# A change to a kernel

A Trainium2 kernel in raw Bass. Each change is traced through the code before it is run; then its result is given, and at the end why.

## The inputs

The reference program's inputs, by name, type and shape:

~~~text
L0_attn_x: float32 [4, 1024, 256]
L0_attn_norm1_w: float32 [256]
L0_attn_Wx: float32 [256, 256]
L0_attn_Wy: float32 [256, 256]
L0_attn_conv_w: float32 [4, 256]
L0_attn_conv_b: float32 [256]
L0_attn_Wi: float32 [256, 256]
L0_attn_Wa: float32 [256, 256]
L0_attn_lam: float32 [256]
L0_attn_Wo: float32 [256, 256]
L0_attn_norm2_w: float32 [256]
L0_attn_Wg: float32 [256, 1024]
L0_attn_Wu: float32 [256, 1024]
L0_attn_Wd: float32 [1024, 256]
L0_ffn_W1: float32 [256, 1024]
L0_ffn_b1: float32 [1024]
L0_ffn_W2: float32 [1024, 256]
L0_ffn_b2: float32 [256]
~~~

## The kernel

This version passes the check below. Parts that the changes do not touch are left out, as marked.

~~~python
from contextlib import ExitStack
import concourse.bass as bass
from concourse import mybir
FP32 = mybir.dt.float32
FP32R = mybir.dt.float32r
ACT = mybir.ActivationFunctionType
ALU = mybir.AluOpType
P = 128
T = 512
TT = T // P
TAPS = 4
LOOKBACK = TAPS - 1
RMS_EPS = 1e-6
# ... lines 14 to 16 left out
SLOTS = 2
LAG_UP = 10
LAG_DOWN = 11
DMA = 16
def griffin_mlp_kernel(nc, x, norm1_w, Wx, Wy, conv_w, conv_b, Wi, Wa, lam, Wo, norm2_w, Wg, Wu, Wd,
                       W1, b1, W2, b2, out):
    B, S, D = x.shape
    H = Wg.shape[1]
    KD = D // P
    KH = H // P
    PAIRS = TT // 2
    CHUNKS = B * S // T
    UNITS = CHUNKS * KH
    assert S == 2 * T and KD == 2 and 2 * D == T and KH == 8
    x_dram = x.rearrange("b s d -> (b s) d").rearrange("(c t p) d -> c p t d", t=TT, p=P)
    out_dram = out.rearrange("b s d -> (b s) d").rearrange("(c t p) d -> c p t d", t=2, p=P)
    ctx = ExitStack()
    with ctx:
        def sb(name, shape, dt=FP32):
            return ctx.enter_context(nc.sbuf_tensor(name, shape, dt))
        def sem(name):
            return ctx.enter_context(nc.semaphore(name))
        dram = {"x": Wx, "y": Wy, "a": Wa, "i": Wi, "o": Wo, "g": Wg, "u": Wu, "d": Wd, "1": W1, "2": W2}
        w_hi, w_lo = {}, {}
# ... lines 41 to 45 left out
        tT_hi = sb("tT_hi", [P, KD, T], FP32R)
        tT_lo = sb("tT_lo", [P, KD, T], FP32R)
        mT_hi = sb("mT_hi", [P, KD, T], FP32R)
        mT_lo = sb("mT_lo", [P, KD, T], FP32R)
# ... lines 50 to 56 left out
        uT_hi = sb("uT_hi", [P, KD, T], FP32R)
        uT_lo = sb("uT_lo", [P, KD, T], FP32R)
        xs = [sb(f"xs{i}", [P, TT, D]) for i in range(2)]
        h1 = [sb("h1_0", [P, TT, D])]
# ... lines 61 to 66 left out
        normed = sb("normed", [P, TT, D])
        xb = sb("xb", [P, KD, T])
        decay = sb("decay", [P, KD, T])
        inp = sb("inp", [P, KD, T])
# ... lines 71 to 82 left out
        NV = 16 + KH
        vec_rows = sb("vec_rows", [NV, P])
        vecs = sb("vecs", [P, NV])
        ident = sb("ident", [P, P])
        b2_rows = sb("b2_rows", [P, D])
        minus_half = sb("minus_half", [P, TT])
        half_c = sb("half_c", [P, KD])
        sp = sb("sp", [P, 5, KD])
        ss1 = sb("ss1", [P, TT])
        ss2 = sb("ss2", [P, TT])
        rstd1 = sb("rstd1", [P, TT])
        rstd2 = sb("rstd2", [P, TT])
# ... lines 95 to 97 left out
        xv = sb("xv", [P, KD, LOOKBACK + T])
        xtail = sb("xtail", [P, KD, LOOKBACK])
        h_last = sb("h_last", [P, KD])
        psum = [ctx.enter_context(nc.psum_tensor(f"psum{i}", [P, T], FP32)) for i in range(8)]
        GATE, UP, DOWN, SECOND, MIX = 0, 1, 2, 4, 6
# ... lines 103 to 108 left out
        def flat(tensor):
            return tensor[:, :, :].rearrange("p k n -> p (k n)")
        def pair_of(tile, q):
            return tile[:, 2 * q:2 * q + 2, :].rearrange("p t d -> p (t d)")
        def gate_bank(r):
# ... lines 114 to 119 stand in the diff
        b2_loaded = sem("b2_loaded")
        w_loaded = {n: sem(f"w_{n}_loaded") for n in dram}
# ... lines 122 to 126 left out
        vecs_transposed = sem("vecs_transposed")
        vecs_ready = sem("vecs_ready")
        lam_step = sem("lam_step")
# ... lines 130 to 135 stand in the diff
        rms1_rstd = sem("rms1_rstd")
        t_ready = sem("t_ready")
        tT_done = sem("tT_done")
        tT_hi_ready = sem("tT_hi_ready")
        tT_lo_ready = sem("tT_lo_ready")
# ... lines 141 to 143 left out
        xtail_saved = sem("xtail_saved")
        tap_done = sem("tap_done")
        taps_added = sem("taps_added")
        xb_hi_ready = sem("xb_hi_ready")
        xb_lo_ready = sem("xb_lo_ready")
        wa_done = sem("wa_done")
        wi_done = sem("wi_done")
        wy_done = sem("wy_done")
        tanh_a_ready = sem("tanh_a_ready")
        tanh_i_ready = sem("tanh_i_ready")
        a_ready = sem("a_ready")
        a_squared = sem("a_squared")
# ... lines 156 to 161 left out
        gy_ready = sem("gy_ready")
        hy_ready = sem("hy_ready")
        hy_hi_ready = sem("hy_hi_ready")
        hy_lo_ready = sem("hy_lo_ready")
        wo_done = sem("wo_done")
        h1_ready = sem("h1_ready")
        h1_squared = sem("h1_squared")
        rms2_ms = sem("rms2_ms")
        rms2_rstd = sem("rms2_rstd")
        u_ready = sem("u_ready")
        xh_ready = sem("xh_ready")
        uT_done = sem("uT_done")
        uT_hi_ready = sem("uT_hi_ready")
        uT_lo_ready = sem("uT_lo_ready")
# ... lines 176 to 202 left out
        def _(sync):
            def load_x(c):
# ... lines 205 to 210 stand in the diff
                               dram[n].rearrange("(k p) n -> p k n", p=P)).then_inc(w_loaded[n], DMA)
            def store_out(c):
                for q in range(PAIRS):
                    sync.wait_ge(out_ready, 4 * c + 2 * q + 2)
# ... lines 215 to 221 stand in the diff
                               src.rearrange("(k p) -> k p", p=P)).then_inc(vecs_loaded, DMA)
            sync.dma_start(vec_rows[VECS["cw"]:VECS["cw"] + TAPS * KD, :],
                           conv_w.rearrange("t (k p) -> (t k) p", p=P)).then_inc(vecs_loaded, DMA)
# ... lines 225 to 229 left out
            sync.dma_start(b2_rows[:, :], b2.partition_broadcast(P)).then_inc(b2_loaded, DMA)
# ... lines 231 to 237 left out
                store_out(c)
            for i in range(2):
# ... lines 240 to 252 stand in the diff
                nc.tensor.matmul(dst, hi, w_lo[n][:, k, :], start=False, stop=False, skip_group_check=True)
                return nc.tensor.matmul(dst, lo, w_hi[n][:, k, :], start=False, stop=stop, skip_group_check=True)
            def transposed(src, done):
                for f in range(KD):
                    for tt in range(TT):
# ... lines 258 to 263 stand in the diff
                return slice(tt * P, (tt + 1) * P)
            def split_done(*names):
                for n in names:
                    pe.wait_ge(hi_split[n], pieces[n])
                    pe.wait_ge(lo_split[n], pieces[n])
# ... lines 269 to 275 stand in the diff
            def mix_x(c):
# ... lines 277 to 282 stand in the diff
                    pe.wait_ge(x1T_lo_ready, 2 * (c - 2) + 2)
                for m in range(KD):
                    product(psum[bank + m][:, :], "a", m, mT_hi, mT_lo).then_inc(wa_done, 1)
            def mix_input(c, bank=MIX):
                for m in range(KD):
                    if bank == MIX:
                        pe.wait_ge(tanh_a_ready, 2 * c + m + 1)
                    product(psum[bank + m][:, :], "i", m, mT_hi, mT_lo).then_inc(wi_done, 1)
            def mix_y(c, bank=MIX):
                for m in range(KD):
                    if bank == MIX:
                        pe.wait_ge(tanh_i_ready, 2 * c + m + 1)
                    product(psum[bank + m][:, :], "y", m, tT_hi, tT_lo).then_inc(wy_done, 1)
            def mix_out(c, bank=MIX):
                pe.wait_ge(hy_lo_ready, 2 * c + 2)
                for tt in range(TT):
                    for k in range(KD):
                        last = product_by_tokens(half_bank(bank, tt), "o", k, mT_hi[:, k, toks(tt)],
                                                 mT_lo[:, k, toks(tt)], k == 0 and tt % 2 == 0, k == KD - 1)
                    if tt % 2:
# ... lines 303 to 310 stand in the diff
                if c + 2 < CHUNKS:
                    pe.wait_ge(tap_done, 2 * (c + 2) + 2)
                elif c + 1 < CHUNKS:
                    pe.wait_ge(uT_lo_ready, 2 * (c + 1) + 2)
# ... lines 315 to 317 left out
            def gate_up(r):
                c, m = divmod(r, KH)
# ... lines 320 to 329 stand in the diff
                    pe.wait_ge(hid_hi_ready, r - LAG_UP)
                product(up_bank(r)[:, :], "u", m, uT_hi, uT_lo).then_inc(up_done, 1)
            def down(r):
# ... lines 333 to 339 stand in the diff
                    last = product_by_tokens(half_bank(DOWN, tt), "d", m, gu_hi[:, r % SLOTS, toks(tt)],
                                             gu_lo[:, r % SLOTS, toks(tt)], m == 0 and tt % 2 == 0, m == KH - 1)
                last.then_inc(d_done, 1)
# ... lines 343 to 358 left out
            def mlp_down(w):
# ... lines 360 to 365 left out
                for tt in range(TT):
                    last = product_by_tokens(half_bank(second_bank(c), tt), "2", m, hid_hi[:, w % SLOTS, toks(tt)],
                                             hid_lo[:, w % SLOTS, toks(tt)], m == 0 and tt % 2 == 0, m == KH - 1)
                last.then_inc(e_done, 1)
            def units(r):
                return 0 <= r < UNITS
            def round_of(r):
# ... lines 373 to 390 stand in the diff
                    split_done("1", "2")
                if r == UNITS + 2:
                    mlp_down(r - LAG_DOWN)
                if units(r - LAG_UP):
# ... lines 395 to 397 left out
                if mixing and m == 0 and p >= 1:
                    mix_x(n)
                if m == 1 and 1 <= p <= CHUNKS:
# ... lines 401 to 450 stand in the diff
                    last = nc.scalar.activation(flat(decay)[:, tt * D:(tt + 1) * D], xs[c % 2][:, tt, :], ACT.Square,
                                                accum_out=ss1[:, tt:tt + 1])
                last.then_inc(x_squared, 1)
            def split_hi(dst, done, ready, c):
# ... lines 455 to 460 stand in the diff
                    act.wait_ge(hy_ready, 2 * c)
                nc.scalar.activation(xv[:, m, LOOKBACK:LOOKBACK + T], psum[MIX + m][:, :],
# ... lines 463 to 481 stand in the diff
                                         scale=0.5).then_inc(tanh_i_ready, 1)
            def exp_decay(c):
                for m in range(KD):
                    act.wait_ge(tanh_a_ready, 2 * c + m + 1)
                    nc.scalar.activation(decay[:, m, :], decay[:, m, :], ACT.Exp, bias=half_c[:, m:m + 1],
                                         scale=half_c[:, m:m + 1]).then_inc(a_ready, 1)
            def square_decay(c):
                act.wait_ge(xtail_saved, c + 1)
                for m in range(KD):
                    act.wait_ge(a_ready, 2 * c + m + 1)
                    nc.scalar.activation(xv[:, m, 0:T], decay[:, m, :], ACT.Square).then_inc(a_squared, 1)
            def gate_scale(c):
                for m in range(KD):
                    act.wait_ge(gate_room, 2 * c + m + 1)
                    nc.scalar.activation(xv[:, m, 0:T], xv[:, m, 0:T], ACT.Sqrt,
                                         scale=-0.25).then_inc(gate_ready, 1)
            def hy_hi(c):
                for m in range(KD):
                    act.wait_ge(hy_ready, 2 * c + m + 1)
                    nc.scalar.activation(mT_hi[:, m, :], gy[:, m, :], ACT.Copy).then_inc(hy_hi_ready, 1)
            def gelu_y(c, bank=MIX):
                if c >= 1:
                    act.wait_ge(hy_lo_ready, 2 * c)
                for m in range(KD):
                    act.wait_ge(wy_done, 2 * c + m + 1)
# ... lines 507 to 519 stand in the diff
                    act.wait_ge(gu_lo_ready, r - SLOTS + 1)
                nc.scalar.activation(gu_raw[:, r % SLOTS, :], gate_bank(r)[:, :],
                                     ACT.Gelu_apprx_tanh).then_inc(gelu_ready, 1)
            def relu(w):
                m = w % KH
                bank = psum[w % 2] if w + LAG_UP >= UNITS else psum[UP]
# ... lines 526 to 543 left out
            def units(r):
                return 0 <= r < UNITS
            def round_of(r):
                p, m = divmod(r, KH)
                n = p + 1
                mixing = n < CHUNKS
                if mixing and m == 1 and p >= 1:
# ... lines 551 to 574 stand in the diff
                    if m == 2:
                        xb_hi(n)
                    if m == 3:
                        tanh_decay(n)
# ... lines 579 to 590 left out
                if mixing:
                    if m == 0 and p >= 1:
                        conv_start(n, 0)
                    if m == 4 and p >= 1:
                        gate_scale(n)
                        act.preload_act_table(ACT.Gelu_apprx_tanh)
                    if m == 6 and n + 1 < CHUNKS:
                        square_x(n + 1)
            square_x(0)
            act.wait_ge(vecs_ready, 1)
            nc.scalar.activation(sp[:, 0, :], vecs[:, VECS["lam"]:VECS["lam"] + KD], ACT.Abs).then_inc(lam_abs, 1)
            act.wait_ge(lam_abs, 1)
            nc.scalar.activation(sp[:, 1, :], sp[:, 0, :], ACT.Exp, scale=-1.0).then_inc(lam_exp, 1)
            weight_hi("x", "n1")
            split_hi(tT_hi, tT_done, tT_hi_ready, 0)
            square_x(1)
            conv_start(0, 0)
            conv_start(0, 1)
# ... lines 609 to 615 stand in the diff
            exp_decay(0)
            square_decay(0)
# ... lines 618 to 624 stand in the diff
            gelu_y(1, bank=DOWN)
            square_h1(0)
            xb_hi(1)
            split_hi(uT_hi, uT_done, uT_hi_ready, 0)
            tanh_decay(1, bank=SECOND)
            tanh_input(1, bank=DOWN)
            act.wait_ge(lo_split["g"], pieces["g"])
            act.wait_ge(lo_split["u"], pieces["u"])
            for r in range(ROUNDS):
                round_of(r)
        @block.vector
        def _(dve):
            def split_lo(dst, hi, hi_ready, ready, c):
                for f in range(KD):
# ... lines 639 to 644 stand in the diff
                    dve.wait_ge(xhead_ready, c + 1)
# ... lines 646 to 665 stand in the diff
            def gated_input(c):
                for m in range(KD):
                    dve.wait_ge(tanh_i_ready, 2 * c + m + 1)
                    nc.vector.scalar_tensor_tensor(inp[:, m, :], inp[:, m, :], 1.0, xb[:, m, :], ALU.add,
                                                   ALU.mult).then_inc(ix_ready, 1)
            def scan_input(c, m):
                dve.wait_ge(gate_ready, 2 * c + m + 1)
                dve.wait_ge(ix_ready, 2 * c + m + 1)
                nc.vector.tensor_tensor(inp[:, m, :], inp[:, m, :], xv[:, m, 0:T], ALU.mult).then_inc(b_ready, 1)
            def scan(c, m):
                begins = c % 2 == 0
                if not begins:
                    dve.wait_ge(h_saved, 2 * c)
                dve.wait_ge(b_ready, 2 * c + m + 1)
                nc.vector.tensor_tensor_scan(xv[:, m, 0:T], decay[:, m, :], inp[:, m, :],
                                             0.0 if begins else h_last[:, m:m + 1],
                                             ALU.mult, ALU.add).then_inc(h_ready, 1)
# ... lines 683 to 694 left out
            def add_mix(c, q, bank=MIX):
                dve.wait_ge(wo_done, 2 * c + q + 1)
                nc.vector.tensor_tensor(pair_of(h1[c % 2], q), psum[bank + q][:, :], pair_of(xs[c % 2], q),
                                        ALU.add).then_inc(h1_ready, 1)
# ... lines 699 to 735 left out
            def gate_lo(r):
                dve.wait_ge(gu_hi_ready, r + 1)
                nc.vector.tensor_tensor(gu_lo[:, r % SLOTS, :], gu_raw[:, r % SLOTS, :],
                                        gu_hi[:, r % SLOTS, :].bitcast(FP32), ALU.subtract).then_inc(gu_lo_ready, 1)
# ... lines 740 to 743 left out
            def weight_lo(n, norm=None, ks=None):
                for k in range(pieces[n]) if ks is None else ks:
# ... lines 746 to 748 left out
                    if norm:
                        ins = nc.vector.scalar_tensor_tensor(dst, src, vec(norm, k), hi, ALU.mult, ALU.subtract)
                    else:
                        ins = nc.vector.tensor_tensor(dst, src, hi, ALU.subtract)
                    ins.then_inc(lo_split[n], 1)
            def units(r):
                return 0 <= r < UNITS
            def scan_both(c):
                for k in range(KD):
                    scan_input(c, k)
                for k in range(KD):
# ... lines 760 to 793 stand in the diff
                if m == 2 and first:
                    split_lo(x1T_lo, x1T_hi, x1T_hi_ready, x1T_lo_ready, f)
                if m == 2 and p == 1:
                    convolve(n, 2)
# ... lines 798 to 843 left out
            def lam_stepped(ins):
                nonlocal steps
# ... lines 846 to 855 stand in the diff
            lam_stepped(nc.vector.tensor_scalar(z, e, 2.0, None, ALU.add))
            lam_stepped(nc.vector.reciprocal(s, z))
# ... lines 858 to 893 stand in the diff
            for r in range(KH, UNITS + 2 * KH + 5):
# ... lines 895 to 912 stand in the diff
            def head(c):
                if c >= 1:
                    pool.wait_ge(hy_ready, 2 * c)
                if c % 2 == 0:
                    nc.gpsimd.memset(xv[:, :, 0:LOOKBACK], 0.0).then_inc(xhead_ready, 1)
                else:
                    pool.wait_ge(xtail_saved, c)
                    nc.gpsimd.tensor_copy(xv[:, :, 0:LOOKBACK], xtail[:, :, :]).then_inc(xhead_ready, 1)
            def tail(c):
                pool.wait_ge(xhead_ready, c + 1)
                pool.wait_ge(xraw_ready, 2 * c + 2)
# ... lines 924 to 931 stand in the diff
            def add_x_h1(c):
                pool.wait_ge(u_ready, 4 * c + 4)
                for q in range(PAIRS):
                    total = pair_of(h1[c % 2], q)
                    nc.gpsimd.tensor_tensor(total, total, pair_of(xs[c % 2], q), ALU.add).then_inc(xh_ready, 1)
# ... lines 937 to 956 left out
            def weight_hi(n, norm=None, ks=None):
                pool.wait_ge(w_loaded[n], DMA)
                for k in range(pieces[n]) if ks is None else ks:
                    nc.gpsimd.tensor_scalar(piece(flat(w_hi[n]), n, k), piece(raw_of[n], n, k),
                                            vec(norm, k) if norm else 1.0, 0.0,
                                            ALU.mult, ALU.add).then_inc(hi_split[n], 1)
            def round_of(r):
                p, m = divmod(r, KH)
                n, f, s = p + 1, p - 1, p - 2
                mixing, first, second = n < CHUNKS, 0 <= f < CHUNKS, 0 <= s < CHUNKS
                if mixing and p >= 1:
                    if m == 0:
                        head(n)
                    if m == 1:
# ... lines 971 to 976 stand in the diff
                if m == 3 and second:
                    for q in range(PAIRS):
# ... lines 979 to 981 left out
                if mixing:
# ... lines 983 to 986 left out
                    if m == 7:
                        if n + 1 < CHUNKS:
                            norm_t(n + 1)
                        add_x_h1(n)
            nc.gpsimd.memset(ident[:, :], 0.0).then_inc(ident_zero, 1)
            nc.gpsimd.memset(minus_half[:, :], -0.5)
# ... lines 993 to 1014 stand in the diff
                round_of(r)
# ... lines 1016 to 1037 left out
~~~

## The check

Each version is built for the chip and then run in the instruction-level simulator with its race detector on. The run must end, and the outputs must be finite and agree with the reference within bounds. A version can fail by a data race, a semaphore race, a deadlock, NaN or inf, wrong values, a read of memory that it has not written, or a refusal by the build. The simulator fills memory that was never written with NaN and refuses most reads of bytes that still belong to an earlier tile.

## Change 1, to the kernel above

~~~diff
--- before.py
+++ after.py
@@ -114,6 +114,14 @@
             return psum[SECOND] if r < KH and r % 2 else psum[GATE]
         def up_bank(r):
             return psum[SECOND + 1] if r < KH and r % 2 else psum[UP]
+        def squares_done(c):
+            return c + 2
+        def half(q):
+            return slice(q * (T // 2), (q + 1) * (T // 2))
+        def pair_bank(bank, q):
+            return psum[bank + q][:, :].rearrange("p (f t) -> p f t", f=KD)
+        def taps_done(c, step, m):
+            return m * LOOKBACK + step + 1 if c == 0 else 6 * c + step * KD + m + 1
         def second_bank(c):
             return DOWN if c == CHUNKS - 1 else SECOND
         vecs_loaded = sem("vecs_loaded")
@@ -130,6 +138,7 @@
         lam_abs = sem("lam_abs")
         lam_exp = sem("lam_exp")
         x_loaded = [sem(f"x_loaded{i}") for i in range(2)]
+        x0_loaded = [sem(f"x0_loaded{q}") for q in range(PAIRS)]
         out_stored = [sem(f"out_stored{i}") for i in range(2)]
         x_squared = sem("x_squared")
         rms1_ms = sem("rms1_ms")
@@ -205,6 +214,10 @@
                 sync.dma_start(xs[c % 2][:, :, :],
                                x_dram[c:c + 1, :, :, :].rearrange("c p t d -> (c p) t d")
                                ).then_inc(x_loaded[c % 2], DMA)
+            def load_first_x(q):
+                sync.dma_start(xs[0][:, 2 * q:2 * q + 2, :],
+                               x_dram[0:1, :, 2 * q:2 * q + 2, :].rearrange("c p t d -> (c p) t d")
+                               ).then_inc(x0_loaded[q], DMA)
             def load_w(n):
                 kt = dram[n].shape[0] // P
                 sync.dma_start(raw_of[n].rearrange("p (k n) -> p k n", k=kt),
@@ -215,7 +228,8 @@
                     at = c * PAIRS + q
                     sync.dma_start(out_dram[at:at + 1, :, :, :].rearrange("c p t d -> (c p) t d"),
                                    rows[c % 2][:, 2 * q:2 * q + 2, :]).then_inc(out_stored[c % 2], DMA)
-            load_x(0)
+            for q in range(PAIRS):
+                load_first_x(q)
             for src, name, n in ((norm1_w, "n1", KD), (conv_b, "cb", KD), (lam, "lam", KD),
                                  (norm2_w, "n2", KD), (b1, "b1", KH)):
                 sync.dma_start(vec_rows[VECS[name]:VECS[name] + n, :],
@@ -240,13 +254,14 @@
                 sync.wait_ge(out_stored[i], CHUNKS // 2 * PAIRS * DMA)
         @block.tensor
         def _(pe):
+            def product_step(dst, n, m, k, hi, lo):
+                cols = slice(m * P, (m + 1) * P)
+                nc.tensor.matmul(dst, w_hi[n][:, k, cols], hi[:, k, :], start=(k == 0), stop=False)
+                nc.tensor.matmul(dst, w_hi[n][:, k, cols], lo[:, k, :], start=False, stop=False)
+                return nc.tensor.matmul(dst, w_lo[n][:, k, cols], hi[:, k, :], start=False, stop=(k == KD - 1))
             def product(dst, n, m, hi, lo):
-                cols = slice(m * P, (m + 1) * P)
                 for k in range(KD):
-                    nc.tensor.matmul(dst, w_hi[n][:, k, cols], hi[:, k, :], start=(k == 0), stop=False)
-                    nc.tensor.matmul(dst, w_hi[n][:, k, cols], lo[:, k, :], start=False, stop=False)
-                    last = nc.tensor.matmul(dst, w_lo[n][:, k, cols], hi[:, k, :],
-                                            start=False, stop=(k == KD - 1))
+                    last = product_step(dst, n, m, k, hi, lo)
                 return last
             def product_by_tokens(dst, n, k, hi, lo, start, stop):
                 nc.tensor.matmul(dst, hi, w_hi[n][:, k, :], start=start, stop=False, skip_group_check=True)
@@ -258,6 +273,15 @@
                         last = nc.tensor.transpose(psum[MIX + f][:, tt * P:(tt + 1) * P],
                                                    src[:, tt, f * P:(f + 1) * P], ident[:, :])
                     last.then_inc(done, 1)
+            def transposed_by_pairs(src, ready, done, bank, fillers):
+                for q in range(PAIRS):
+                    pe.wait_ge(ready, 2 * q + 2)
+                    for tt in (2 * q, 2 * q + 1):
+                        for f in range(KD):
+                            last = nc.tensor.transpose(pair_bank(bank, q)[:, f, (tt % 2) * P:(tt % 2 + 1) * P],
+                                                       src[:, tt, f * P:(f + 1) * P], ident[:, :])
+                    last.then_inc(done, 1)
+                    keep_running(fillers[q], DOWN)
             def half_bank(bank, tt):
                 return psum[bank + tt // 2][:, (tt % 2) * D:(tt % 2 + 1) * D]
             def toks(tt):
@@ -269,7 +293,7 @@
             def transpose_t(c):
                 if c == 1:
                     pe.wait_ge(tap_done, 2)
-                elif c >= 2:
+                else:
                     pe.wait_ge(uT_lo_ready, 2 * c)
                 pe.wait_ge(t_ready, 4 * c + 4)
                 transposed(normed, tT_done)
@@ -277,6 +301,22 @@
                 pe.wait_ge(tT_lo_ready, 2 * c + 2)
                 for m in range(KD):
                     product(psum[MIX + m][:, :], "x", m, tT_hi, tT_lo).then_inc(wx_done, 1)
+            def first_decay(bank):
+                for k in range(KD):
+                    pe.wait_ge(xb_lo_ready, k + 1)
+                    for m in range(KD):
+                        last = product_step(psum[bank + m][:, :], "a", m, k, mT_hi, mT_lo)
+                        if k == KD - 1:
+                            last.then_inc(wa_done, 1)
+            def first_out(bank):
+                for q in range(PAIRS):
+                    for k in range(KD):
+                        if q == 0:
+                            pe.wait_ge(hy_lo_ready, k + 1)
+                        for tt in (2 * q, 2 * q + 1):
+                            last = product_by_tokens(half_bank(bank, tt), "o", k, mT_hi[:, k, toks(tt)],
+                                                     mT_lo[:, k, toks(tt)], k == 0 and tt % 2 == 0, k == KD - 1)
+                    last.then_inc(wo_done, 1)
             def mix_decay(c, bank=MIX):
                 pe.wait_ge(xb_lo_ready, 2 * c + 2)
                 if c >= 2:
@@ -303,8 +343,6 @@
                         last.then_inc(wo_done, 1)
             def transpose_u(c):
                 pe.wait_ge(u_ready, 4 * c + 4)
-                if c == 0:
-                    pe.wait_ge(tap_done, 4)
                 transposed(normed, uT_done)
             def transpose_x1(c):
                 pe.wait_ge(x1_ready, 4 * c + 4)
@@ -320,10 +358,15 @@
                 if m == 0:
                     pe.wait_ge(uT_lo_ready, 2 * c + 2)
                 if r == 1:
-                    pe.wait_ge(tanh_a_ready, 4)
+                    pe.wait_ge(h1_ready, 2)
                 elif r >= 2:
                     pe.wait_ge(gelu_ready, r - 1 if r < KH else r)
+                if r == 0:
+                    split_done("g")
                 product(gate_bank(r)[:, :], "g", m, uT_hi, uT_lo).then_inc(gate_done, 1)
+                if r == 0:
+                    mix_x(1)
+                    split_done("u")
                 if r >= 2:
                     pe.wait_ge(gu_ready, r - 1 if r < KH else r)
                 if r > LAG_UP:
@@ -333,7 +376,7 @@
                 c, m = divmod(r, KH)
                 pe.wait_ge(gu_lo_ready, r + 1)
                 if r == 0:
-                    pe.wait_ge(tanh_i_ready, 4)
+                    pe.wait_ge(gy_ready, 2 * KD)
                 elif m == 0:
                     pe.wait_ge(s1_ready, 2 * c)
                 for tt in range(TT):
@@ -373,18 +416,30 @@
                 p, m = divmod(r, KH)
                 n = p + 1
                 mixing = n < CHUNKS
+                if r == KH:
+                    down(r - 1)
                 if units(r):
                     gate_up(r)
+                if r == 0:
+                    pe.wait_ge(gy_ready, KD)
+                    mix_y(1, bank=DOWN)
+                if r == 2:
+                    mix_decay(1)
+                    mix_input(1)
+                if r == 6:
+                    mix_out(1)
                 if mixing and m == 0 and p >= 1:
                     transpose_t(n)
                 if mixing and m == 3 and p >= 1:
                     mix_decay(n)
-                if mixing and m == 7:
+                if mixing and m == 7 and p >= 1:
                     transpose_u(n)
                 if r == 1:
                     split_done("d")
-                if units(r - 1):
+                if units(r - 1) and r != KH:
                     down(r - 1)
+                if r == 7:
+                    transpose_u(1)
                 if mixing and m == 3 and p >= 1:
                     mix_input(n)
                 if r == LAG_UP:
@@ -401,50 +456,51 @@
                     transpose_x1(p - 1)
                 if mixing and m == 4 and p >= 1:
                     mix_y(n)
-                if mixing and m == 5:
+                if mixing and m == 5 and p >= 1:
                     mix_out(n)
             def keep_running(times, bank):
                 for _ in range(times):
                     nc.tensor.matmul(psum[bank][:, 0:P], ident[:, :], ident[:, :], start=True, stop=True)
             pe.wait_ge(ident_ready, 1)
+            keep_running(10, SECOND)
+            pe.wait_ge(vecs_loaded, 6 * DMA)
+            nc.tensor.transpose(psum[UP][:, 0:NV], vec_rows[:, :], ident[0:NV, 0:NV]).then_inc(vecs_transposed, 1)
             keep_running(8, SECOND)
-            pe.wait_ge(vecs_loaded, 6 * DMA)
-            nc.tensor.transpose(psum[GATE][:, 0:NV], vec_rows[:, :], ident[0:NV, 0:NV]).then_inc(vecs_transposed, 1)
-            keep_running(14, SECOND)
-            transpose_t(0)
-            keep_running(5, SECOND)
+            transposed_by_pairs(normed, t_ready, tT_done, MIX, (6, 9))
             split_done("x")
             mix_x(0)
+            keep_running(36, SECOND)
+            split_done("a")
+            pe.wait_ge(vecs_ready, 1)
+            first_decay(GATE)
+            split_done("i")
+            mix_input(0, bank=SECOND)
+            transpose_t(1)
             split_done("y")
             mix_y(0, bank=DOWN)
-            transpose_t(1)
-            keep_running(9, SECOND)
-            split_done("a", "i")
-            pe.wait_ge(vecs_ready, 1)
-            mix_decay(0, bank=GATE)
-            mix_input(0, bank=SECOND)
-            mix_x(1)
-            pe.wait_ge(gy_ready, KD)
-            mix_y(1, bank=DOWN)
             pe.wait_ge(tanh_a_ready, KD)
             keep_running(28, GATE)
             split_done("o")
-            mix_out(0, bank=GATE)
             pe.wait_ge(tanh_i_ready, KD)
-            keep_running(24, SECOND)
-            transpose_u(0)
-            mix_decay(1, bank=SECOND)
-            pe.wait_ge(gy_ready, 2 * KD)
-            mix_input(1, bank=DOWN)
-            split_done("g", "u")
+            first_out(SECOND)
+            pe.wait_ge(gy_ready, KD)
+            keep_running(16, DOWN)
+            transposed_by_pairs(normed, u_ready, uT_done, GATE, (6, 10))
+            pe.wait_ge(uT_lo_ready, 2)
             for r in range(ROUNDS):
                 round_of(r)
         @block.scalar
         def _(act):
+            def square_first_x():
+                for q in range(PAIRS):
+                    act.wait_ge(x0_loaded[q], DMA)
+                    for tt in (2 * q, 2 * q + 1):
+                        last = nc.scalar.activation(flat(decay)[:, tt * D:(tt + 1) * D], xs[0][:, tt, :], ACT.Square,
+                                                    accum_out=ss1[:, tt:tt + 1])
+                    last.then_inc(x_squared, 1)
             def square_x(c):
-                act.wait_ge(x_loaded[c % 2], (c // 2 + 1) * DMA)
-                if c >= 1:
-                    act.wait_ge(rms1_ms, c)
+                act.wait_ge(x_loaded[c % 2], (c // 2 + c % 2) * DMA)
+                act.wait_ge(rms1_ms, squares_done(c - 1))
                 if c >= 2:
                     act.wait_ge(h_ready, 2 * c)
                 for tt in range(TT):
@@ -455,6 +511,10 @@
                 for f in range(KD):
                     act.wait_ge(done, 2 * c + f + 1)
                     nc.scalar.activation(dst[:, f, :], psum[MIX + f][:, :], ACT.Copy).then_inc(ready, 1)
+            def split_hi_by_pairs(dst, bank, done, ready):
+                for q in range(PAIRS):
+                    act.wait_ge(done, q + 1)
+                    nc.scalar.activation(dst[:, :, half(q)], pair_bank(bank, q), ACT.Copy).then_inc(ready, 1)
             def conv_start(c, m):
                 act.wait_ge(wx_done, 2 * c + m + 1)
                 if c >= 1:
@@ -463,19 +523,19 @@
                                      ACT.Copy).then_inc(xraw_ready, 1)
                 nc.scalar.activation(xb[:, m, :], psum[MIX + m][:, :], ACT.Identity, bias=vec("cb", m),
                                      scale=vec("cw", LOOKBACK * KD + m)).then_inc(tap_done, 1)
-            def xb_hi(c):
-                for m in range(KD):
-                    act.wait_ge(taps_added, 6 * c + 4 + m + 1)
+            def xb_hi(c, ms=range(KD)):
+                for m in ms:
+                    act.wait_ge(taps_added, taps_done(c, LOOKBACK - 1, m))
                     nc.scalar.activation(mT_hi[:, m, :], xb[:, m, :], ACT.Copy).then_inc(xb_hi_ready, 1)
             def tanh_decay(c, bank=MIX):
-                act.wait_ge(x_squared, max(c + 1, 2))
+                act.wait_ge(x_squared, squares_done(max(c, 1)))
                 for m in range(KD):
                     act.wait_ge(wa_done, 2 * c + m + 1)
                     nc.scalar.activation(decay[:, m, :], psum[bank + m][:, :], ACT.Tanh,
                                          scale=0.5).then_inc(tanh_a_ready, 1)
             def tanh_input(c, bank=MIX):
                 if c >= 1:
-                    act.wait_ge(h1_squared, c)
+                    act.wait_ge(h1_squared, squares_done(c - 1))
                 for m in range(KD):
                     act.wait_ge(wi_done, 2 * c + m + 1)
                     nc.scalar.activation(inp[:, m, :], psum[bank + m][:, :], ACT.Tanh,
@@ -507,13 +567,26 @@
                     nc.scalar.activation(gy[:, m, :], psum[bank + m][:, :],
                                          ACT.Gelu_apprx_tanh).then_inc(gy_ready, 1)
             def square_h1(c):
-                if c >= 1:
-                    act.wait_ge(rms2_ms, c)
+                act.wait_ge(rms2_ms, squares_done(c - 1))
                 for tt in range(TT):
                     act.wait_ge(h1_ready, 2 * c + tt // 2 + 1)
                     last = nc.scalar.activation(flat(inp)[:, tt * D:(tt + 1) * D], h1[c % 2][:, tt, :], ACT.Square,
                                                 accum_out=ss2[:, tt:tt + 1])
                 last.then_inc(h1_squared, 1)
+            def square_first_h1():
+                for q in range(PAIRS):
+                    act.wait_ge(h1_ready, q + 1)
+                    for tt in (2 * q, 2 * q + 1):
+                        last = nc.scalar.activation(flat(inp)[:, tt * D:(tt + 1) * D], h1[0][:, tt, :], ACT.Square,
+                                                    accum_out=ss2[:, tt:tt + 1])
+                    last.then_inc(h1_squared, 1)
+            def first_norm_u():
+                act.wait_ge(tT_done, 4)
+                for q in range(PAIRS):
+                    act.wait_ge(rms2_rstd, q + 1)
+                    for tt in (2 * q, 2 * q + 1):
+                        nc.scalar.activation(normed[:, tt, :], h1[0][:, tt, :], ACT.Copy,
+                                             scale=rstd2[:, tt:tt + 1]).then_inc(u_ready, 1)
             def gelu_gate(r):
                 act.wait_ge(gate_done, r + 1)
                 if r >= SLOTS:
@@ -551,24 +624,33 @@
                     conv_start(n, 1)
                 if 1 <= p <= CHUNKS and m == 2:
                     split_hi(x1T_hi, x1T_done, x1T_hi_ready, p - 1)
-                if mixing and m == 6:
+                if mixing and m == 6 and p >= 1:
                     square_h1(n)
                 if units(r):
                     gelu_gate(r)
                 if mixing and p == 0:
                     if m == 0:
+                        conv_start(n, 0)
+                        conv_start(n, 1)
+                        gelu_y(n, bank=DOWN)
+                    if m == 1:
+                        weight_hi("2")
+                        xb_hi(n)
+                    if m == 2:
+                        tanh_decay(n)
                         exp_decay(n)
+                        tanh_input(n)
                         square_decay(n)
                         act.preload_act_table(ACT.Gelu_apprx_tanh)
-                    if m == 2:
+                    if m == 3:
                         gate_scale(n)
                         act.preload_act_table(ACT.Gelu_apprx_tanh)
-                    if m == 1:
+                    if m == 4:
                         weight_hi("1")
-                    if m == 3:
-                        weight_hi("2")
-                    if m == 4:
+                    if m == 5:
                         hy_hi(n)
+                    if m == 6:
+                        square_h1(n)
                 if mixing and p >= 1:
                     if m == 0:
                         split_hi(tT_hi, tT_done, tT_hi_ready, n)
@@ -609,7 +691,6 @@
             gelu_y(0, bank=DOWN)
             xb_hi(0)
             split_hi(tT_hi, tT_done, tT_hi_ready, 1)
-            weight_hi("g", "n2")
             tanh_decay(0, bank=GATE)
             weight_hi("o")
             act.wait_ge(consts_ready, 1)
@@ -618,7 +699,6 @@
             tanh_input(0, bank=SECOND)
             gate_scale(0)
             act.preload_act_table(ACT.Gelu_apprx_tanh)
-            weight_hi("u", "n2")
             hy_hi(0)
             conv_start(1, 0)
             conv_start(1, 1)
@@ -639,6 +719,24 @@
                     dve.wait_ge(hi_ready, 2 * c + f + 1)
                     nc.vector.tensor_tensor(dst[:, f, :], psum[MIX + f][:, :], hi[:, f, :].bitcast(FP32),
                                             ALU.subtract).then_inc(ready, 1)
+            def split_lo_by_pairs(dst, hi, bank, hi_ready, ready):
+                for q in range(PAIRS):
+                    dve.wait_ge(hi_ready, q + 1)
+                    nc.vector.tensor_tensor(dst[:, :, half(q)], pair_bank(bank, q), hi[:, :, half(q)].bitcast(FP32),
+                                            ALU.subtract).then_inc(ready, 1)
+            def first_norm_t():
+                for q in range(PAIRS):
+                    dve.wait_ge(rms1_rstd, q + 1)
+                    for tt in (2 * q, 2 * q + 1):
+                        nc.vector.tensor_scalar(normed[:, tt, :], xs[0][:, tt, :], rstd1[:, tt:tt + 1], None,
+                                                ALU.mult).then_inc(t_ready, 1)
+            def squared_decay():
+                dve.wait_ge(xtail_saved, 1)
+                for m in range(KD):
+                    dve.wait_ge(a_ready, m + 1)
+                    nc.vector.tensor_tensor(xv[:, m, 0:T], decay[:, m, :], decay[:, m, :],
+                                            ALU.mult).then_inc(a_squared, 1)
+                    room(0, [m])
             def convolve_half(c, step, m):
                 tap = LOOKBACK - 1 - step
                 if step == 0:
@@ -646,20 +744,20 @@
                     dve.wait_ge(xraw_ready, 2 * c + m + 1)
                     dve.wait_ge(tap_done, 2 * c + m + 1)
                 else:
-                    dve.wait_ge(taps_added, 6 * c + (step - 1) * KD + m + 1)
+                    dve.wait_ge(taps_added, taps_done(c, step - 1, m))
                 nc.vector.scalar_tensor_tensor(
                     xb[:, m, :], xv[:, m, tap:tap + T], vec("cw", tap * KD + m), xb[:, m, :],
                     ALU.mult, ALU.add).then_inc(taps_added, 1)
             def convolve(c, step):
                 for m in range(KD):
                     convolve_half(c, step, m)
-            def xb_lo(c):
-                for m in range(KD):
+            def xb_lo(c, ms=range(KD)):
+                for m in ms:
                     dve.wait_ge(xb_hi_ready, 2 * c + m + 1)
                     nc.vector.tensor_tensor(mT_lo[:, m, :], xb[:, m, :], mT_hi[:, m, :].bitcast(FP32),
                                             ALU.subtract).then_inc(xb_lo_ready, 1)
-            def room(c):
-                for m in range(KD):
+            def room(c, ms=range(KD)):
+                for m in ms:
                     dve.wait_ge(a_squared, 2 * c + m + 1)
                     nc.vector.tensor_scalar(xv[:, m, 0:T], xv[:, m, 0:T], 1.0, -GATE_FLOOR, ALU.subtract,
                                             ALU.min).then_inc(gate_room, 1)
@@ -760,34 +858,43 @@
                     scan(c, k)
             def first_period(r):
                 n = 1
-                if r == 1:
+                if r == 3:
                     room(n)
-                if r == 6:
+                if r == 4:
+                    for k in range(KD):
+                        scan_input(n, k)
+                if r == 7:
                     for q in range(PAIRS):
                         add_mix(n, q)
                 gate_times_up(r)
                 if r == 0:
+                    convolve(n, 0)
+                if r == 1:
+                    convolve(n, 1)
+                if r == 3:
                     gated_input(n)
                 if r == 4:
+                    for k in range(KD):
+                        scan(n, k)
+                gate_lo(r)
+                if r == 1:
+                    convolve(n, 2)
+                    xb_lo(n)
+                if r == 2:
+                    weight_lo("2")
+                if r == 4:
                     gated(n)
+                if r == 5:
                     hy_lo(n)
                 if r == 7:
-                    split_lo(uT_lo, uT_hi, uT_hi_ready, uT_lo_ready, n)
-                gate_lo(r)
-                if r == 2:
                     weight_lo("1", ks=[0])
-                if r == 3:
-                    scan_both(n)
-                if r == 4:
-                    weight_lo("1", ks=[1])
-                if r == 5:
-                    weight_lo("2", ks=[0])
-                if r == 6:
-                    weight_lo("2", ks=[1])
             def round_of(r):
                 p, m = divmod(r, KH)
                 n, f, s = p + 1, p - 1, p - 2
                 mixing, first, second = n < CHUNKS, 0 <= f < CHUNKS, 0 <= s < CHUNKS
+                if r == KH:
+                    split_lo(uT_lo, uT_hi, uT_hi_ready, uT_lo_ready, 1)
+                    weight_lo("1", ks=[1])
                 if m == 1 and first:
                     normalise(f, 0, 0, x1_ready)
                     normalise(f, 0, 1, x1_ready)
@@ -846,10 +953,9 @@
                 steps += 1
                 ins.then_inc(lam_step, 1)
                 dve.wait_ge(lam_step, steps)
-            dve.wait_ge(vecs_transposed, 1)
-            nc.vector.tensor_copy(vecs[:, :], psum[0][:, 0:NV]).then_inc(vecs_ready, 1)
-            dve.wait_ge(vecs_ready, 1)
+            first_norm_t()
             weight_lo("x", "n1")
+            split_lo_by_pairs(tT_lo, tT_hi, MIX, tT_hi_ready, tT_lo_ready)
             lams = vecs[:, VECS["lam"]:VECS["lam"] + KD]
             e, z, s, poly = (sp[:, i, :] for i in (1, 2, 3, 4))
             dve.wait_ge(lam_exp, 1)
@@ -858,36 +964,36 @@
             lam_stepped(nc.vector.tensor_tensor(s, s, e, ALU.mult))
             lam_stepped(nc.vector.tensor_tensor(z, s, s, ALU.mult))
             lam_stepped(nc.vector.tensor_scalar(poly, z, 1.0 / 17.0, None, ALU.mult))
-            for odd in range(15, 1, -2):
+            for odd in range(15, 5, -2):
+                lam_stepped(nc.vector.scalar_tensor_tensor(poly, poly, 1.0 / odd, z, ALU.add, ALU.mult))
+            for step in range(LOOKBACK):
+                convolve_half(0, step, 0)
+            convolve_half(0, 0, 1)
+            weight_lo("a")
+            xb_lo(0, [0])
+            convolve_half(0, 1, 1)
+            convolve_half(0, 2, 1)
+            weight_lo("i")
+            xb_lo(0, [1])
+            for odd in range(5, 1, -2):
                 lam_stepped(nc.vector.scalar_tensor_tensor(poly, poly, 1.0 / odd, z, ALU.add, ALU.mult))
             lam_stepped(nc.vector.scalar_tensor_tensor(poly, poly, 1.0, s, ALU.add, ALU.mult))
             lam_stepped(nc.vector.tensor_scalar(z, lams, 0.0, -0.5 * C_CONST, ALU.max, ALU.mult))
             nc.vector.scalar_tensor_tensor(half_c[:, :], poly, -C_CONST, z, ALU.mult,
                                            ALU.add).then_inc(consts_ready, 1)
-            split_lo(tT_lo, tT_hi, tT_hi_ready, tT_lo_ready, 0)
             weight_lo("y", "n1")
-            weight_lo("a")
-            weight_lo("i")
-            for step in range(LOOKBACK):
-                convolve(0, step)
-            xb_lo(0)
-            split_lo(tT_lo, tT_hi, tT_hi_ready, tT_lo_ready, 1)
-            weight_lo("g", "n2")
-            weight_lo("o")
-            room(0)
+            squared_decay()
             gated_input(0)
             scan_both(0)
+            weight_lo("o")
             gated(0)
             hy_lo(0)
+            for q in range(PAIRS):
+                add_mix(0, q, bank=SECOND)
+            weight_lo("g", "n2")
+            split_lo(tT_lo, tT_hi, tT_hi_ready, tT_lo_ready, 1)
+            split_lo_by_pairs(uT_lo, uT_hi, GATE, uT_hi_ready, uT_lo_ready)
             weight_lo("u", "n2")
-            convolve_half(1, 0, 0)
-            add_mix(0, 0, bank=GATE)
-            convolve_half(1, 0, 1)
-            add_mix(0, 1, bank=GATE)
-            convolve(1, 1)
-            convolve(1, 2)
-            xb_lo(1)
-            split_lo(uT_lo, uT_hi, uT_hi_ready, uT_lo_ready, 0)
             weight_lo("d")
             for r in range(KH):
                 first_period(r)
@@ -895,18 +1001,27 @@
                 round_of(r)
         @block.gpsimd
         def _(pool):
+            def first_rms(ss, squared, ms_done, rstd, rstd_ready):
+                for q in range(PAIRS):
+                    tiles = slice(2 * q, 2 * q + 2)
+                    pool.wait_ge(squared, q + 1)
+                    nc.gpsimd.tensor_scalar(rstd[:, tiles], ss[:, tiles], 1.0 / D, RMS_EPS, ALU.mult,
+                                            ALU.add).then_inc(ms_done, 1)
+                    pool.wait_ge(ms_done, q + 1)
+                    nc.gpsimd.tensor_tensor(rstd[:, tiles], rstd[:, tiles], minus_half[:, tiles],
+                                            ALU.pow).then_inc(rstd_ready, 1)
             def rms(c, ss, squared, ms_done, rstd, rstd_ready):
-                pool.wait_ge(squared, c + 1)
+                pool.wait_ge(squared, squares_done(c))
                 nc.gpsimd.tensor_scalar(rstd[:, :], ss[:, :], 1.0 / D, RMS_EPS, ALU.mult,
                                         ALU.add).then_inc(ms_done, 1)
-                pool.wait_ge(ms_done, c + 1)
+                pool.wait_ge(ms_done, squares_done(c))
                 nc.gpsimd.tensor_tensor(rstd[:, :], rstd[:, :], minus_half[:, :], ALU.pow).then_inc(rstd_ready, 1)
             def norm_t(c):
                 if c == 1:
                     pool.wait_ge(tT_done, 2)
                 elif c >= 2:
                     pool.wait_ge(uT_done, 2 * c)
-                pool.wait_ge(rms1_rstd, c + 1)
+                pool.wait_ge(rms1_rstd, squares_done(c))
                 for tt in range(TT):
                     nc.gpsimd.tensor_scalar(normed[:, tt, :], xs[c % 2][:, tt, :], rstd1[:, tt:tt + 1], 0.0,
                                             ALU.mult, ALU.add).then_inc(t_ready, 1)
@@ -924,8 +1039,8 @@
                 nc.gpsimd.tensor_copy(xtail[:, :, :], xv[:, :, T:T + LOOKBACK]).then_inc(xtail_saved, 1)
             def norm_u(c):
                 rms(c, ss2, h1_squared, rms2_ms, rstd2, rms2_rstd)
-                pool.wait_ge(tT_done, 2 * max(c, 1) + 2)
-                pool.wait_ge(rms2_rstd, c + 1)
+                pool.wait_ge(tT_done, 2 * c + 2)
+                pool.wait_ge(rms2_rstd, squares_done(c))
                 for tt in range(TT):
                     nc.gpsimd.tensor_scalar(normed[:, tt, :], h1[c % 2][:, tt, :], rstd2[:, tt:tt + 1], 0.0,
                                             ALU.mult, ALU.add).then_inc(u_ready, 1)
@@ -971,6 +1086,8 @@
                         tail(n)
                 if r < UNITS:
                     gate_hi(r)
+                if r == 2:
+                    add_x_h1(0)
                 if m == 0 and first:
                     for q in range(PAIRS):
                         ln_scale(f, 0, q)
@@ -993,22 +1110,16 @@
             pool.wait_ge(ident_zero, 1)
             nc.gpsimd.affine_select(out=ident[:, :], in_=ident[:, :], compare_op=ALU.not_equal, fill=1.0,
                                     base=0, pattern=[[-1, P]], channel_multiplier=1).then_inc(ident_ready, 1)
-            rms(0, ss1, x_squared, rms1_ms, rstd1, rms1_rstd)
-            norm_t(0)
             head(0)
-            pool.wait_ge(vecs_ready, 1)
-            weight_hi("y", "n1")
-            weight_hi("a")
-            weight_hi("i")
+            first_rms(ss1, x_squared, rms1_ms, rstd1, rms1_rstd)
+            pool.wait_ge(t_ready, 4)
             rms(1, ss1, x_squared, rms1_ms, rstd1, rms1_rstd)
             norm_t(1)
             tail(0)
-            pool.wait_ge(xb_lo_ready, KD)
+            head(1)
+            first_rms(ss2, h1_squared, rms2_ms, rstd2, rms2_rstd)
             weight_hi("d")
-            head(1)
             tail(1)
-            norm_u(0)
-            add_x_h1(0)
             pool.wait_ge(b2_loaded, DMA)
             pool.wait_ge(lo_split["u"], pieces["u"])
             for r in range(CHUNKS * KH + 2 * KH + 5):
~~~

### Trace

1. The diff, in its order.
- Helpers `squares_done`, `half`, `pair_bank`, `taps_done`: counts for the rms semaphores, column halves, a view of a bank, convolution counts.
- Semaphores `x0_loaded[0..1]`; sync splits chunk 0's load into two DMAs on `xs[0]`.
- PE: `product_step`, `transposed_by_pairs`, `first_decay`, `first_out`; `transpose_t`, `transpose_u`, `gate_up`, `down` waits; a new order for period 0; a new prologue, with `vec_rows` transposed into `psum[UP]` instead of `psum[GATE]`.
- ACT: defines `square_first_x`, `split_hi_by_pairs`, `square_first_h1`, `first_norm_u`; changes the waits of `square_x`, `xb_hi`, `tanh_decay`, `tanh_input`, `square_h1`; reorders period 0; drops `weight_hi("g", "n2")` and `weight_hi("u", "n2")`.
- DVE: defines `split_lo_by_pairs`, `first_norm_t`, `squared_decay`; reorders period 0 and the prologue; drops the wait on `vecs_transposed` and the copy into `vecs`.
- Pool: `first_rms`, new counts in `rms`, `norm_t`, `norm_u`; drops `rms(0)`, `norm_t(0)`, the wait on `vecs_ready`, `weight_hi` of `y`, `a`, `i`, the wait on `xb_lo_ready`, `norm_u(0)`; moves `add_x_h1(0)` to round 2.

2. Load of chunk 0. Before, `load_x(0)` incremented `x_loaded[0]` by 16. Now `load_first_x(q)` increments `x0_loaded[q]`, each by 16, into `xs[0][:, 2 * q:2 * q + 2, :]`. The slices 0:2 and 2:4 are disjoint and cover TT = 4. Each DMA has its own semaphore, and 16 is a full completion by the Trainium skill's DMA page ("DMA: Bandwidth & Descriptors"). For chunk 2 the wait is (2 // 2 + 0) * 16 = 16, for chunk 1 it is (0 + 1) * 16 = 16, for chunk 3 (1 + 1) * 16 = 32. These agree with one load fewer on `x_loaded[0]`.

3. Who waits for `x0_loaded`? The only wait is in `square_first_x`: `act.wait_ge(x0_loaded[q], DMA)`. Question: does the ACT prologue call `square_first_x`? The prologue of ACT, right after its round functions, reads in the unchanged text:
`square_x(0)`
`act.wait_ge(vecs_ready, 1)`
then Abs, Exp, `weight_hi("x", "n1")`, `split_hi(tT_hi, tT_done, tT_hi_ready, 0)`, `square_x(1)`, `conv_start(0, 0)`, `conv_start(0, 1)`.
These are lines 599 to 608 of the old file. The hunk before them is `-551,24 +624,33`, which leaves an offset of +82. The next is `-609,7 +691,6`, which starts at the same offset +82. Nothing between them was altered, so `square_x(0)` stands, and no printed line calls `square_first_x`. Left-out lines belong to the old text and cannot call a name that is new.

4. `square_x(0)` with the new body. The first wait is `act.wait_ge(x_loaded[c % 2], (c // 2 + c % 2) * DMA)` with c = 0: the threshold is 0, met at once. The next is `act.wait_ge(rms1_ms, squares_done(c - 1))`: `squares_done(-1)` = -1 + 2 = 1. So ACT waits for `rms1_ms` >= 1 before its first Square. The old guard `if c >= 1` is gone.

5. Who increments `rms1_ms`? It is passed as `ms_done` to `first_rms(ss1, x_squared, rms1_ms, rstd1, rms1_rstd)` and then to `rms(1, ...)` and later `rms` calls, all on Pool. In `first_rms`, q = 0: `pool.wait_ge(squared, q + 1)` needs `x_squared` >= 1, and the `.then_inc(ms_done, 1)` comes after it. Pool's queue reaches this after the identity and `head(0)`, whose memset waits for nothing at c = 0 (`if c >= 1` is false). So Pool stops at `x_squared` >= 1.

6. Who increments `x_squared`? `last.then_inc(x_squared, 1)` in `square_x` and in `square_first_x`. The second is never called. The first is on ACT, behind the wait of step 4. ACT waits for `rms1_ms` 1, Pool waits for `x_squared` 1, and each increment lies behind the other's wait. Could a later `rms` call break it? It would be on the same Pool queue, behind `first_rms`. Could another ACT instruction give `x_squared`? All are behind the same wait on the ACT queue. The cycle holds on every schedule.

7. The other engines. DVE begins with `first_norm_t()`, which waits `rms1_rstd` >= 1, from Pool after step 5; it stays. PE runs `keep_running(10, SECOND)`, waits `vecs_loaded` >= 96, transposes into `psum[UP]`, runs 8 more fillers, then `transposed_by_pairs` waits `t_ready` >= 2; it stays. Sync ends at a wait that depends on those engines. The whole kernel stops.

8. A second break on the same path. `vecs_ready` had its increment in `nc.vector.tensor_copy(vecs[:, :], psum[0][:, 0:NV]).then_inc(vecs_ready, 1)`, now removed. No added line reads `psum[UP]` into `vecs` or waits for `vecs_transposed`. The ACT wait `act.wait_ge(vecs_ready, 1)` and PE's own would then never be met, even if step 6 were not there.

9. Third, the halves of the weights. Pool's `weight_hi("y", "n1")`, `weight_hi("a")`, `weight_hi("i")` and ACT's `weight_hi` of `g` and `u` are removed and no added line replaces them, while PE keeps `split_done("a")` and the like. `hi_split` for those names would stay short by the printed lines. Likewise `h1_squared` for `first_rms(ss2, ...)` needs `square_first_h1`, which nothing calls; the ACT prologue still has `square_h1(0)`, whose new wait is `rms2_ms` >= 1, the same cycle again.

10. Could anything fail before the stop? PE's early accesses write `psum[SECOND]` and `psum[UP]` only, with no reader, all on one queue in issue order; the PSUM page of the Trainium skill ("PSUM — Partial Sum Buffer") says matmuls start and complete in program order. Pool's memsets touch `ident`, `minus_half` and the head of `xv`; `minus_half` is not read before the stop. `ident` is read by PE only after `ident_ready`. The two x DMAs write disjoint bytes and nothing reads them.

11. Is the build likely to object first? `pair_bank` splits 512 columns into 2 by 256 and the four 128-column transposes of a pair fill one bank of 2 KiB. `tensor_tensor` and `tensor_scalar` on Pool read SBUF only. `keep_running` is defined before the first call of `transposed_by_pairs`. The two new semaphores take no SBUF. No refusal shows in the printed lines.

12. Ranking. The ACT–Pool cycle over `rms1_ms` and `x_squared` is first and certain on every schedule, since it blocks ACT's first instruction. The missing `vecs_ready` increment and the missing weight splits come behind it and would also be hangs. The forecast is a deadlock at the start of the run.

Verdict before the run: it deadlocks (chance of passing: 2 in 100).

### Result

The version deadlocked.

~~~text
DeadlockException: Deadlock detected!
simulate(): machine quiescent with 68 timeline(s) still parked — deadlock:
  core 0 I-142: parked on SemWait { wait: SyncWait { sync_type: semaphore, id: 149, ant_name: Some("t_ready"), wait_mode: sem_ge_imm, wait_value: Some(2), wait_reg: None }, receive_overhead_ns: 29 }
  core 0 I-4242: parked on SemWait { wait: SyncWait { sync_type: semaphore, id: 147, ant_name: Some("rms1_ms"), wait_mode: sem_ge_imm, wait_value: Some(1), wait_reg: None }, receive_overhead_ns: 8 }
[cut]
~~~

## Trying a fix

Steps 4 to 6 found it: `rms1_ms` >= 1 parks ACT in `square_x(0)`, and `t_ready` >= 2 parks PE; the list is cut. Steps 8 and 9 name the rest. ACT's prologue must call the new helpers, supply `vecs` and weights, and drop work moved to the rounds.

~~~diff
--- before.py
+++ after.py
@@ -679,5 +679,7 @@
                     if m == 6 and n + 1 < CHUNKS:
                         square_x(n + 1)
-            square_x(0)
+            square_first_x()
+            act.wait_ge(vecs_transposed, 1)
+            nc.scalar.activation(vecs[:, :], psum[UP][:, 0:NV], ACT.Copy).then_inc(vecs_ready, 1)
             act.wait_ge(vecs_ready, 1)
             nc.scalar.activation(sp[:, 0, :], vecs[:, VECS["lam"]:VECS["lam"] + KD], ACT.Abs).then_inc(lam_abs, 1)
@@ -685,28 +687,28 @@
             nc.scalar.activation(sp[:, 1, :], sp[:, 0, :], ACT.Exp, scale=-1.0).then_inc(lam_exp, 1)
             weight_hi("x", "n1")
-            split_hi(tT_hi, tT_done, tT_hi_ready, 0)
+            split_hi_by_pairs(tT_hi, MIX, tT_done, tT_hi_ready)
             square_x(1)
             conv_start(0, 0)
             conv_start(0, 1)
-            gelu_y(0, bank=DOWN)
-            xb_hi(0)
-            split_hi(tT_hi, tT_done, tT_hi_ready, 1)
+            weight_hi("a")
+            xb_hi(0, [0])
+            weight_hi("i")
+            xb_hi(0, [1])
+            weight_hi("y", "n1")
             tanh_decay(0, bank=GATE)
-            weight_hi("o")
             act.wait_ge(consts_ready, 1)
             exp_decay(0)
-            square_decay(0)
             tanh_input(0, bank=SECOND)
             gate_scale(0)
             act.preload_act_table(ACT.Gelu_apprx_tanh)
+            weight_hi("o")
+            gelu_y(0, bank=DOWN)
             hy_hi(0)
-            conv_start(1, 0)
-            conv_start(1, 1)
-            gelu_y(1, bank=DOWN)
-            square_h1(0)
-            xb_hi(1)
-            split_hi(uT_hi, uT_done, uT_hi_ready, 0)
-            tanh_decay(1, bank=SECOND)
-            tanh_input(1, bank=DOWN)
+            weight_hi("g", "n2")
+            split_hi(tT_hi, tT_done, tT_hi_ready, 1)
+            square_first_h1()
+            first_norm_u()
+            split_hi_by_pairs(uT_hi, GATE, uT_done, uT_hi_ready)
+            weight_hi("u", "n2")
             act.wait_ge(lo_split["g"], pieces["g"])
             act.wait_ge(lo_split["u"], pieces["u"])
~~~

`square_first_x` breaks the cycle, the copy supplies `vecs_ready`, and the weight order follows DVE's. `gelu_y(0)` now follows `xb_hi(0)`, as PE requires, and precedes the overwrite of `tT_hi`. Chunk 1 and the square of the decay are counted once. The main risk is in left-out lines: the order of the weight loads and possible shared buffers behind `raw_of`. A hidden race or deadlock there remains possible, but the printed counts close. Chance of passing: 77 in 100.

The patched version passed the check.

The run confirms that the printed counts close and that the unseen weight loads and buffers admit this order; it was in the simulator, not on a chip. The patch cures the fault and keeps the change. "Steps 8 and 9 name the rest" is too wide: neither names the uncalled `first_norm_u` and `split_hi_by_pairs`, `gelu_y(0)` ahead of `xb_hi(0)`, the doubled `square_decay(0)` or the chunk 1 calls left in the prologue. With `split_hi` kept for chunk 0, the copy would read each bank as one feature block, while `pair_bank` lays it out as one pair of token tiles. No hunk was tested alone. By the printed waits DVE could copy `psum[UP]` into `vecs` instead, but that was not run.

## Why change 1 failed

The deciding rule comes from the code: two queues stop for good when each increment stands behind the other's wait. Before the change, `if c >= 1` kept `square_x(0)` off `rms1_ms`, and its load wait was a full `DMA` on `x_loaded[0]`. A chip would hang too, since the Trainium skill's hang page ("Debugging Trainium Hangs") names an unsatisfiable set of semaphore waits as a cause.

The trace in hindsight. The forecast was right, and steps 3 to 6 decided it: no call of `square_first_x`, threshold 1 from `squares_done(-1)`, and the two-way wait between ACT and Pool. The recounts agree: load thresholds 0, 16, 16 and 32 for chunks 0, 1, 2 and 3, an offset of +82 on both sides of the untouched prologue.

The later hangs of steps 8 and 9 (`vecs_ready`, the halves of y, a, i, g and u, and `square_h1(0)` on `rms2_ms`) were not run by themselves. The patched version has none of them: it adds the copy, the `weight_hi` calls and `square_first_h1()`. The finding of the deadlock did not rest on left-out lines.

To carry over. When a change adds a special first-chunk helper and drops the `c >= 1` guard from the general one, check that the helper is called and evaluate the general one's waits at c = 0 wherever it still is.
